# A change to a kernel

A Trainium2 kernel in Tile. Each change is traced through the code before it is run; then its result is given, and at the end why.

## The inputs

From the reference program:

~~~python
kernel_name = 'mk_perceiver_d1_seqx_r4_b5f8c8'
~~~

The reference program's inputs, by name, type and shape:

~~~text
x: float32 [64, 32, 256]
ctx_768: float32 [64, 257, 192]
L0_xattn_Wq: float32 [256, 256]
L0_xattn_bq: float32 [256]
L0_xattn_Wk: float32 [192, 256]
L0_xattn_bk: float32 [256]
L0_xattn_Wv: float32 [192, 256]
L0_xattn_bv: float32 [256]
L0_xattn_Wo: float32 [256, 256]
L0_xattn_bo: float32 [256]
L0_attn_W: float32 [256, 256]
L0_attn_proj: float32 [256]
L0_attn_concat_w: float32 [256, 512]
L0_attn_concat_b: float32 [256]
L0_ffn_Wg: float32 [8, 256]
L0_ffn_W1: float32 [8, 1024, 256]
L0_ffn_b1: float32 [8, 1024]
L0_ffn_Wo: float32 [256, 512]
L0_ffn_bo: float32 [256]
~~~

## The kernel

This version passes the check below. Parts that the changes do not touch are left out, as marked.

~~~python
from contextlib import ExitStack
import concourse.bass as bass
import concourse.tile as tile
from concourse.bass import ds
from concourse import mybir
from concourse.masks import make_identity
from concourse._compat import with_exitstack
F32 = mybir.dt.float32
F32R = mybir.dt.float32r
I32 = mybir.dt.int32
AF = mybir.ActivationFunctionType
ALU = mybir.AluOpType
AX = mybir.AxisListType
PSUM = bass.MemoryType.PSUM
DRAM = bass.MemoryType.DRAM
NK = 257
KP = 258
CLAMP = 10000.0
# ... lines 19 to 25 stand in the diff
    NT = NB // 4
    GB = min(16, NB)
    with ExitStack() as ctx:
        wp = ctx.enter_context(tc.tile_pool(name="s1w", bufs=1))
        cx = ctx.enter_context(tc.tile_pool(name="s1c", bufs=2))
        p2 = ctx.enter_context(tc.tile_pool(name="s1b", bufs=2))
        p3 = ctx.enter_context(tc.tile_pool(name="s1d", bufs=3))
        qp = ctx.enter_context(tc.tile_pool(name="s1q", bufs=2))
        dp = ctx.enter_context(tc.tile_pool(name="s1dr", bufs=1, space=DRAM))
        psL = ctx.enter_context(tc.tile_pool(name="psL", bufs=3, space=PSUM))
        psK = ctx.enter_context(tc.tile_pool(name="psK", bufs=2, space=PSUM))
        psP = ctx.enter_context(tc.tile_pool(name="psP", bufs=2, space=PSUM))
        psO = ctx.enter_context(tc.tile_pool(name="psO", bufs=1, space=PSUM))
        def split(shape, raw, name):
            h = wp.tile(shape, F32R, name=name + "h")
            l = wp.tile(shape, F32R, name=name + "l")
            V.tensor_copy(h, raw)
            V.tensor_tensor(l, raw, f32(h), ALU.subtract)
            return h, l
        raws = {}
        with tc.tile_pool(name="s1raw", bufs=1) as rp:
            W = {}
            for nm, src in (("wk", wk), ("wv", wv)):
# ... lines 49 to 68 left out
            bob = C["bob"]
# ... lines 70 to 101 left out
        xt, qd, qq = {}, {}, {}
        def lnq(gi):
            nt = GB // 4
            mv = p2.tile([128, nt, 2], F32, name="mv")
            for t in range(nt):
                xx = cx.tile([128, 256], F32, name="xx", bufs=10)
                nc.sync.dma_start(xx, x[gi * GB * 32 + t * 128: gi * GB * 32 + (t + 1) * 128])
                xt[gi * nt + t] = xx
                st = p2.tile([128, 6], F32, name="st")
                V.bn_stats(st, xx)
                V.bn_aggr(mv[:, t, :], st)
            rs = p2.tile([128, nt], F32, name="rs")
# ... lines 114 to 123 left out
            for t in range(nt):
                xx = xt[gi * nt + t]
                xn = p2.tile([128, 256], F32, name="xn")
# ... lines 127 to 149 left out
        def qblock(b):
            gi, o = b // GB, (b % GB) * 32
# ... lines 152 to 161 left out
        raw, ch = {}, {}
# ... lines 163 to 170 left out
        def ctxsplit(b2):
            r1, r2 = raw.pop(b2)
            t1 = cx.tile([128, 2, KP], F32R, name="t1")
            t2 = cx.tile([128, 2, KP], F32R, name="t2")
# ... lines 175 to 181 left out
        def kproj(b):
            t1, t2, t3 = (t[:, b % 2, :] for t in ch[b // 2])
            kh = p2.tile([128, 2, KP], F32R, name="kh")
            kl = p2.tile([128, 2, KP], F32R, name="kl")
            w1, w2 = W["wk1"], W["wk2"]
            for c in range(2):
                ps = psK.tile([128, 512], F32, name="kv")
                cs = slice(c * 128, c * 128 + 128)
                for i, (w, t) in enumerate(((w1[0], t1), (w1[1], t1), (w1[0], t2), (w2[0], t3), (w2[1], t3))):
                    T.matmul(ps[:, 0:KP], w[:, cs], t, start=i == 0, stop=i == 4)
                S.activation(kh[:, c], ps[:, 0:KP], AF.Identity, bias=bks[:, c:c + 1],
                             accum_out=kflag[:, b, c:c + 1])
                V.scalar_tensor_tensor(kl[:, c], ps[:, 0:KP], bks[:, c:c + 1], f32(kh[:, c]), ALU.add, ALU.subtract)
            kk[b] = (kh, kl)
        vv = {}
        def vproj(b):
            t1, t2, t3 = (t[:, b % 2, :] for t in ch[b // 2])
            w1, w2 = W["wv1"], W["wv2"]
            v = vts_[b % 3]
            ps = psK.tile([128, 512], F32, name="kv")
            for kt in range(2):
                ks = slice(kt * 128, kt * 128 + 128)
                for i, (t, w) in enumerate(((t1, w1[0]), (t1, w1[1]), (t2, w1[0]), (t3, w2[0]), (t3, w2[1]))):
# ... lines 205 to 211 stand in the diff
            mx = p3.tile([128, 4], F32, name="mx")
            nm = p3.tile([128, 4], F32, name="nm")
            P = p2.tile([128, 4, NK], F32, name="P")
            for g in range(4):
                c, r = g // 2, slice((g % 2) * 64, (g % 2) * 64 + 64)
                L = psL.tile([128, 512], F32, name="L")
                for i, (q, k) in enumerate(((qh, kh), (qh, kl), (ql, kh))):
# ... lines 219 to 225 stand in the diff
            P = pp.pop(b)
            v = vv.pop(b)
            i4 = b % 4
            if i4 == 0:
                oq["O"] = p2.tile([128, 4, 4, 16], F32, name="Ob")
# ... lines 231 to 233 left out
            for g2 in range(2):
                pt = psP.tile([128, 4, 128], F32, name="PT")
                for j in range(4):
                    T.transpose(pt[:, j], P[:, 2 * g2 + j // 2, (j % 2) * 128:(j % 2) * 128 + 128], ident)
                ps = p3.tile([128, 4, 128], F32, name="PTs")
                V.tensor_scalar(ps, pt, 1.0, None, ALU.min)
# ... lines 240 to 242 left out
            V.tensor_scalar(oq["t"][:, i4], P[:, :, 256], 1.0, None, ALU.min)
            V.tensor_copy(oq["s"][:, i4], po[:, :, 64])
            for h in range(4):
                r = slice(32 * h, 32 * h + 32)
                S.copy(oq["O"][r, i4], po[r, :, 16 * h:16 * h + 16])
            if i4 == 3:
                finish(b // 4)
        def finish(t4):
            O, s, t = oq["O"], oq["s"], oq["t"]
            rec = p2.tile([128, 4, 4], F32, name="rec")
            G.tensor_tensor(s, s, t, ALU.add)
            V.reciprocal(rec, s)
            tv = p2.tile([128, 4, 4, 16], F32, name="tv")
            G.tensor_tensor(tv, vtail[:, 4 * t4:4 * t4 + 4], t.unsqueeze(3).broadcast_to([128, 4, 4, 16]), ALU.mult)
            G.tensor_tensor(O, O, tv, ALU.add)
            On = p2.tile([128, 4, 2, 64], F32, name="On")
            for d in range(2):
                G.tensor_tensor(On[:, :, d].rearrange("p b (g e) -> p b g e", g=4), O,
                                rec.unsqueeze(3).broadcast_to([128, 4, 4, 16]), ALU.mult)
            pt = psP.tile([128, 4, 128], F32, name="PT")
            for i in range(4):
                T.transpose(pt[:, i], On[:, i].rearrange("p a b -> p (a b)"), ident)
            ot = p2.tile([128, 4, 4, 32], F32R, name="ot")
            pv_ = pt.rearrange("p b (h q) -> p h b q", h=4)
            S.copy(ot, pv_)
            V.tensor_tensor(ot[64:128], pv_[64:128], f32(ot[64:128]), ALU.subtract)
            px = psO.tile([128, 4, 65], F32, name="O")
            pxv = px.rearrange("p a b -> p (a b)")[:, 0:256]
            for h in range(4):
                lt = ot[:, h].rearrange("p b q -> p (b q)")
                T.matmul(pxv, lt, Wo[0][:, h], start=h == 0, stop=False)
                T.matmul(pxv, lt, Wo[1][:, h], start=False, stop=h == 3)
            xo = p2.tile([128, 256], F32, name="xo")
# ... lines 276 to 281 stand in the diff
        ctxsplit(0)
        qblock(0)
        kproj(0)
        vproj(0)
# ... lines 286 to 291 stand in the diff
                ctxsplit(b // 2 + 1)
                qblock(b + 2)
            if b < NB:
                logits(b)
            if b + 1 < NB:
# ... lines 297 to 299 left out
            if b + 1 < NB:
                vproj(b + 1)
        fl = p2.tile([128, 2], F32, name="fl")
        V.tensor_reduce(fl[:, 0:1], kflag, AX.XY, ALU.add)
        V.tensor_reduce(fl[:, 1:2], qflag, AX.XY, ALU.add)
        ok = p2.tile([128, 2], F32, name="ok")
        V.tensor_tensor(ok, fl, fl, ALU.is_equal)
        pf = psO.tile([128, 4, 65], F32, name="O")
        T.matmul(pf[0:1, 0, 0:2], C["one"], ok, start=True, stop=True)
        V.tensor_reduce(C["nok"], pf[0:1, 0, 0:2], AX.X, ALU.add)
        V.tensor_copy(C["noki"], C["nok"])
def uniform(tc, C, x, ctxT, wvt, wo, x1d):
    nc = tc.nc
    V, T = nc.vector, nc.tensor
    n = nc.values_load(C["noki"][0:1, 0:1], min_val=0, max_val=256)
    with tc.If(n < 256):
        with ExitStack() as ctx:
            p = ctx.enter_context(tc.tile_pool(name="un", bufs=1))
            p2 = ctx.enter_context(tc.tile_pool(name="un2", bufs=2))
            ps = ctx.enter_context(tc.tile_pool(name="unp", bufs=1, space=PSUM))
# ... lines 320 to 335 left out
            pt = ps.tile([64, 4, 64], F32, name="pt")
# ... lines 337 to 344 left out
            V.tensor_tensor(r, po, C["bob"][0:64], ALU.add)
            rd = dr.tile([64, 256], F32, name="rd")
            nc.sync.dma_start(rd, r)
            for i in range(16):
                xx = p2.tile([128, 256], F32, name="xx")
                rr = p2.tile([128, 256], F32, name="rr")
                nc.sync.dma_start(xx, x[i * 128:i * 128 + 128])
                for b in range(4):
                    nc.sync.dma_start(rr[32 * b:32 * b + 32], rd[4 * i + b:4 * i + b + 1].broadcast_to([32, 256]))
                V.tensor_tensor(xx, xx, rr, ALU.add)
                nc.sync.dma_start(x1d[i * 128:i * 128 + 128], xx)
def consts(tc, pool):
    nc = tc.nc
    ident = pool.tile([128, 128], F32, name="ident")
    make_identity(nc, ident)
    mask4 = pool.tile([128, 4], F32, name="mask4")
    nc.vector.tensor_reduce(mask4, ident.rearrange("p (s h d) -> p h s d", s=2, h=4), AX.XY, ALU.add)
    one = pool.tile([128, 1], F32, name="one")
    nc.gpsimd.memset(one, 1.0)
    bob = pool.tile([128, 256], F32, name="bob")
    nok = pool.tile([1, 1], F32, name="nok")
    noki = pool.tile([1, 1], I32, name="noki")
    return {"ident": ident, "mask4": mask4, "one": one, "bob": bob, "nok": nok, "noki": noki}
BF = mybir.dt.bfloat16
U32 = mybir.dt.uint32
E = 8
NTOK = 2048
# ... lines 372 to 377 stand in the diff
    ve = pool.tile(shape, F32, name="rs_v")
    t = pool.tile(shape, F32, name="rs_t")
    G.tensor_scalar(ve, var, EPS, None, ALU.add)
    G.tensor_tensor(out, ve, half.broadcast_to(shape), ALU.pow)
    G.tensor_tensor(t, out, out, ALU.mult)
# ... lines 383 to 392 stand in the diff
        xs = C["xs"]
        gb = dp.tile([2 * NTOK + 1 + 128 * NSLOT, 512], F32, name="gb")
        x2d = dp.tile([NTOK, 256], F32, name="x2d")
        W1h = big.tile([128, 2, 2, E * 512], F32R, name="W1h")
# ... lines 397 to 406 stand in the diff
    with ExitStack() as ctx:
# ... lines 408 to 424 stand in the diff
                V.tensor_tensor(l[:, i:i + 2], r, f32(h[:, i:i + 2]), ALU.subtract)
            return h, l
        Wh, Wl = wsplit(w2, 2, "w2")
        Ch, Cl = wsplit(cwt, 4, "cw")
        pj = wp.tile([128, 2], F32, name="pj")
# ... lines 430 to 437 stand in the diff
        G.memset(half, -0.5)
        ones = wp.tile([128, 128], BF, name="ones")
        G.memset(ones, 1.0)
        tri = wp.tile([128, 128], BF, name="tri")
        G.affine_select(tri, ones, pattern=[[1, 128]], base=-1, channel_multiplier=-1,
# ... lines 443 to 462 stand in the diff
        G.iota(ebase, pattern=[[NTOK, E]], base=0, channel_multiplier=0, allow_small_or_imprecise_dtypes=True)
        tokid = wp.tile([128, 16, 2], F32, name="tokid")
        G.iota(tokid, pattern=[[128, 16], [NTOK, 2]], base=0, channel_multiplier=1, allow_small_or_imprecise_dtypes=True)
        Lb = [wp.tile([128, 2, 64], F32, name=f"Lb{i}") for i in range(2)]
        BD = [wp.tile([128, 2, 2, 64], F32, name=f"BD{i}") for i in range(2)]
# ... lines 468 to 537 stand in the diff
            at = p1.tile([128, 2, 128], F32, name="at")
            S.copy(at, pa)
# ... lines 540 to 578 stand in the diff
                    T.transpose(pt[:, c, u], rows[u][0][:, c * 128:(c + 1) * 128], ident)
            xg = p1.tile([128, 2, 2, 128], F32, name="xg")
            S.copy(xg, pt)
            pg = psC.tile([128, 2, E], F32, name="G")
            for u in range(2):
                for c in range(2):
                    T.matmul(pg[:, u], xg[:, c, u], wg[:, c], start=c == 0, stop=c == 1)
            mg = p2.tile([128, 2], F32, name="mg")
            V.tensor_reduce(mg, pg, AX.X, ALU.max)
# ... lines 588 to 632 stand in the diff
            iu = p2.tile([128, 2, 2], U32, name="iu")
            V.tensor_copy(iu, ix)
            for u in range(2):
                for k in range(2):
                    i = G.indirect_dma_start(xs[:, :], bass.IndirectOffsetOnAxis(iu[:, u, k:k + 1], 0),
                                             rows[u][k], None).ins
                    if sc_insts:
# ... lines 640 to 658 stand in the diff
        V.tensor_copy(ni, n)
        V.tensor_scalar(ni, ni, 7, None, ALU.logical_shift_right)
        V.tensor_copy(n, ni)
        le = p1.tile([1, E, E], F32, name="le")
        G.memset(le, 1.0)
        G.affine_select(le, le, pattern=[[1, E], [-1, E]], base=0, channel_multiplier=0,
                        compare_op=ALU.is_ge, fill=0.0)
        V.tensor_tensor(le, le, n.unsqueeze(1).broadcast_to([1, E, E]), ALU.mult)
        cum = p1.tile([1, E], F32, name="cum")
        V.tensor_reduce(cum, le, AX.X, ALU.add)
        si = p1.tile([1, NSLOT], F32, name="si")
        G.iota(si, pattern=[[1, NSLOT]], base=0, channel_multiplier=0, allow_small_or_imprecise_dtypes=True)
        ge = p1.tile([1, NSLOT, E], F32, name="ge")
        V.tensor_tensor(ge, si.unsqueeze(2).broadcast_to([1, NSLOT, E]), cum.unsqueeze(1).broadcast_to([1, NSLOT, E]),
                        ALU.is_ge)
        ef = p1.tile([1, NSLOT], F32, name="ef")
        V.tensor_reduce(ef, ge, AX.X, ALU.add)
        V.tensor_tensor(ge, ge, n.unsqueeze(1).broadcast_to([1, NSLOT, E]), ALU.mult)
        of = p1.tile([1, NSLOT], F32, name="of")
        V.tensor_reduce(of, ge, AX.X, ALU.add)
        V.tensor_tensor(of, si, of, ALU.subtract)
        V.scalar_tensor_tensor(of, ef, 16.0, of, ALU.mult, ALU.add)
        V.tensor_scalar(of, of, 128.0, float(E * NTOK), ALU.mult, ALU.min)
        V.tensor_scalar(ef, ef, float(E - 1), 512.0, ALU.min, ALU.mult)
        V.tensor_copy(ei[:, 0, 0:NSLOT], ef)
        V.tensor_copy(ei[:, 1, 0:NSLOT], of)
def slots(tc, C, W1h, W1l, b1, ei, xs, gb):
    nc = tc.nc
    V, S, G, T = nc.vector, nc.scalar, nc.gpsimd, nc.tensor
    ident = C["ident"]
    with ExitStack() as ctx:
        wp = ctx.enter_context(tc.tile_pool(name="s3w", bufs=1))
        p2 = ctx.enter_context(tc.tile_pool(name="s3b", bufs=2))
        p3 = ctx.enter_context(tc.tile_pool(name="s3c", bufs=3))
        psT = ctx.enter_context(tc.tile_pool(name="psT3", bufs=2, space=PSUM))
        psH = ctx.enter_context(tc.tile_pool(name="psH3", bufs=6, space=PSUM))
        dummy = wp.tile([128, NSLOT], F32, name="dummy")
        G.iota(dummy, pattern=[[128, NSLOT]], base=2 * NTOK + 1, channel_multiplier=1, allow_small_or_imprecise_dtypes=True)
        b1s = wp.tile([128, 2, E * 512], F32, name="b1s")
        for h in (1, 0):
            nc.scalar.dma_start(b1s[:, h], b1[h:h + 1].broadcast_to([128, E * 512]))
        sc = []
        pend = {}
        def fetch(s):
            r0 = nc.sync.value_load(ei[0:1, 1, s:s + 1], min_val=0, max_val=E * NTOK)
            xr = p3.tile([128, ROW], F32, name="xr", bufs=4)
            nc.sync.dma_start(xr, xs[ds(r0, 128), :])
# ... lines 706 to 717 stand in the diff
            xh = p2.tile([128, 2, 128], F32R, name="xh")
# ... lines 719 to 724 stand in the diff
                k = 0
                for a, w in ((xh, W1h), (xh, W1l), (xl, W1h)):
                    for c in range(2):
                        T.matmul(ph, a[:, c], w[:, c, h, ds(eo, 512)], start=k == 0, stop=k == 5)
                        k += 1
                hs = p2.tile([128, 512], F32, name=f"hs{h}")
                V.tensor_tensor(hs, ph, b1s[:, h, ds(eo, 512)], ALU.add)
                hh.append(hs)
# ... lines 733 to 749 stand in the diff
    with ExitStack() as ctx:
        wp = ctx.enter_context(tc.tile_pool(name="s4w", bufs=1))
        p2 = ctx.enter_context(tc.tile_pool(name="s4b", bufs=2))
        p3 = ctx.enter_context(tc.tile_pool(name="s4c", bufs=3))
        psT = ctx.enter_context(tc.tile_pool(name="psT4", bufs=3, space=PSUM))
        psO = ctx.enter_context(tc.tile_pool(name="psO4", bufs=3, space=PSUM))
        raw = wp.tile([128, 4, 256], F32, name="wor")
        nc.scalar.dma_start(raw, wot.rearrange("(c p) n -> p c n", p=128))
        Oh = wp.tile([128, 4, 256], F32R, name="Oh")
# ... lines 759 to 773 stand in the diff
            V.scalar_tensor_tensor(gs, g2, cc[:, j, 1:2], t, ALU.mult, ALU.add)
            pt = psT.tile([128, 4, 128], F32, name="T")
            for c in range(4):
                T.transpose(pt[:, c], gs[:, c * 128:(c + 1) * 128], ident)
            gh = p2.tile([128, 4, 128], F32R, name="gh")
# ... lines 779 to 784 stand in the diff
                for c in range(4):
                    T.matmul(po, a[:, c], w[:, c], start=k == 0, stop=k == 11)
                    k += 1
# ... lines 788 to 816 stand in the diff
    import numpy as np
    c = np.zeros((192, 64, KP), np.float32)
    c[:, :, :NK] = i["ctx_768"].transpose(2, 0, 1)
    wv = i["L0_xattn_Wv"]
    wo = i["L0_xattn_Wo"].reshape(4, 4, 16, 256).transpose(0, 2, 1, 3).reshape(64, 4, 256)
    return {
        "x": i["x"].reshape(NTOK, 256),
        "ctxT": c,
        "wq": i["L0_xattn_Wq"],
        "wk": i["L0_xattn_Wk"],
        "wv": wv,
        "wvt": wv.reshape(192, 4, 4, 16).transpose(0, 2, 1, 3).reshape(192, 256),
        "wo": np.concatenate([wo, wo], 0),
        "bq": i["L0_xattn_bq"],
        "bk": i["L0_xattn_bk"],
        "bv": i["L0_xattn_bv"].reshape(4, 4, 16).transpose(0, 2, 1).reshape(64, 4),
        "bo": i["L0_xattn_bo"],
        "w2": i["L0_attn_W"],
        "proj": i["L0_attn_proj"],
# ... lines 836 to 842 stand in the diff
    }
def kernel(**inputs):
    import numpy as np
    import concourse.bacc as bacc
    from concourse.bass_utils import run_bass_kernel_spmd
    nc = bacc.Bacc("TRN2", target_bir_lowering=False, num_devices=1)
    laid = _layout({k: np.asarray(v) for k, v in inputs.items()})
    arrays, args = {}, []
    for name in _INS:
        a = np.ascontiguousarray(laid[name])
# ... lines 853 to 859 stand in the diff
~~~

## The check

Each version is built for the chip and then run in the instruction-level simulator with its race detector on. The run must end, and the outputs must be finite and agree with the reference within bounds. A version can fail by a data race, a semaphore race, a deadlock, NaN or inf, wrong values, a read of memory that it has not written, or a refusal by the build. The simulator fills memory that was never written with NaN and refuses most reads of bytes that still belong to an earlier tile. Tile gives a tile its slot at its first write; tiles of one tag take their slots in the order in which the code first writes them, while other ready work may be reordered; a deadlock over slots is found when the kernel is built.

## Change 1, to the kernel above

~~~diff
--- before.py
+++ after.py
@@ -19,7 +19,7 @@
 EPS = 1e-5
 def f32(ap):
     return ap.bitcast(F32)
-def stage1(tc, C, x, ctxT, wq, wk, wv, wvt, wo, bq, bk, bv, bo, x1d, NB):
+def stage1(tc, C, x, ctxT, wq, wk, wv, wvt, wo, bq, bk, bv, bo, w1t, x1d, NB):
     nc = tc.nc
     V, S, G, T = nc.vector, nc.scalar, nc.gpsimd, nc.tensor
     ident, mask4 = C["ident"], C["mask4"]
@@ -205,7 +205,7 @@
                     T.matmul(ps[:, kt * 256:kt * 256 + 256], t[:, ks], w, start=i == 0, stop=i == 4)
             S.copy(v[:, :, :, 0:64], ps.rearrange("p (t g d) -> p t g d", t=2, g=4))
             vv[b] = v
-        pp = {}
+        pp, last = {}, {}
         def logits(b):
             kh, kl = kk.pop(b)
             qh, ql = qd.pop(b)
@@ -219,7 +219,7 @@
                     T.matmul(L[:, 0:KP], q[c][r], k[r, c], start=i == 0, stop=i == 2)
                 V.tensor_scalar(L[:, 0:NK], L[:, 0:NK], -CLAMP, -CLAMP, ALU.max, ALU.max, accum_out=mx[:, g:g + 1])
                 V.tensor_scalar(nm[:, g:g + 1], mx[:, g:g + 1], CLAMP, -1.0, ALU.min, ALU.mult)
-                S.activation(P[:, g], L[:, 0:NK], AF.Exp, bias=nm[:, g:g + 1])
+                last["exp"] = S.activation(P[:, g], L[:, 0:NK], AF.Exp, bias=nm[:, g:g + 1])
             pp[b] = P
         oq = {}
         def pv(b):
@@ -276,6 +276,8 @@
             V.tensor_tensor(xo, pxv, xt.pop(t4), ALU.add)
             nc.sync.dma_start(x1d[t4 * 128:(t4 + 1) * 128], xo)
         NB2 = NB // 2
+        fill = fill_rows(tc, wp, C)
+        w1 = split_w1(tc, C, wp, w1t)
         load(0)
         load(1)
         lnq(0)
@@ -286,6 +288,10 @@
         for b in range(NB + 1):
             if b % 2 == 0 and b // 2 + 2 < NB2:
                 load(b // 2 + 2)
+            if 8 <= b:
+                fill(b - 8, last["exp"])
+            if b < NB:
+                w1(b)
             if b % GB == GB - 6 and b // GB + 1 < NB // GB:
                 lnq(b // GB + 1)
             if b % 2 == 0 and b // 2 + 1 < NB2:
@@ -372,6 +378,10 @@
 NSLOT = 39
 ROW = 257
 NEG = -3.4028234663852886e38
+def follow(tc, late, early):
+    tc.add_manual_dep(late.ins, early.ins.name,
+                      mybir.DependencyInfo(mybir.DependencyClass.Sync, mybir.DependencyReason.SCHED_ONLY),
+                      reason="leaves the memory to the loads that are needed first")
 def rstd(nc, pool, out, var, half):
     G = nc.gpsimd
     shape = list(var.shape)
@@ -383,10 +393,21 @@
     G.tensor_tensor(t, t, ve, ALU.mult)
     G.tensor_scalar(t, t, -0.5, 1.5, ALU.mult, ALU.add)
     G.tensor_tensor(out, out, t, ALU.mult)
-def stage23(tc, C, x1d, w2, proj, cwt, cb, wgt, w1t, b1, wot, bo2, out):
+def split_w1(tc, C, pool, w1t):
     nc = tc.nc
-    V, S, G, T = nc.vector, nc.scalar, nc.gpsimd, nc.tensor
-    ident = C["ident"]
+    n = 256
+    def step(b):
+        sl = slice(b * n, b * n + n)
+        raw = pool.tile([128, n], F32, name="w1r", bufs=3)
+        h = pool.tile([128, n], F32R, name="w1h", bufs=3)
+        l = pool.tile([128, n], F32R, name="w1l", bufs=3)
+        nc.sync.dma_start(raw, w1t[:, sl])
+        nc.vector.tensor_copy(h, raw)
+        nc.gpsimd.tensor_tensor(l, raw, f32(h), ALU.subtract)
+        nc.sync.dma_start(f32(C["w1hd"][:, sl]), f32(h))
+        nc.sync.dma_start(f32(C["w1ld"][:, sl]), f32(l))
+    return step
+def stage23(tc, C, x1d, w2, proj, cwt, cb, wgt, b1, wot, bo2, out):
     with ExitStack() as ctx:
         big = ctx.enter_context(tc.tile_pool(name="big", bufs=1))
         dp = ctx.enter_context(tc.tile_pool(name="s3dr", bufs=1, space=DRAM))
@@ -397,10 +418,10 @@
         W1l = big.tile([128, 2, 2, E * 512], F32R, name="W1l")
         cc = big.tile([128, 16, 2], F32, name="cc")
         ei = big.tile([1, 2, NSLOT + 1], I32, name="ei")
-        gate(tc, C, x1d, w2, proj, cwt, cb, wgt, w1t, bo2, W1h, W1l, cc, ei, xs, x2d)
+        gate(tc, C, x1d, w2, proj, cwt, cb, wgt, W1h, W1l, cc, ei, xs, x2d)
         slots(tc, C, W1h, W1l, b1, ei, xs, gb)
-        combine(tc, C, wot, gb, cc, x2d, out)
-def gate(tc, C, x1d, w2, proj, cwt, cb, wgt, w1t, bo2, W1h, W1l, cc, ei, xs, x2d):
+        combine(tc, C, wot, bo2, gb, cc, x2d, out)
+def gate(tc, C, x1d, w2, proj, cwt, cb, wgt, W1h, W1l, cc, ei, xs, x2d):
     nc = tc.nc
     V, S, G, T = nc.vector, nc.scalar, nc.gpsimd, nc.tensor
     ident = C["ident"]
@@ -408,17 +429,16 @@
         wp = ctx.enter_context(tc.tile_pool(name="s2w", bufs=1))
         p1 = ctx.enter_context(tc.tile_pool(name="s2a", bufs=1))
         p2 = ctx.enter_context(tc.tile_pool(name="s2b", bufs=2))
+        p3 = ctx.enter_context(tc.tile_pool(name="s2c", bufs=3))
         psT = ctx.enter_context(tc.tile_pool(name="psT", bufs=2, space=PSUM))
         psA = ctx.enter_context(tc.tile_pool(name="psA", bufs=2, space=PSUM))
         psB = ctx.enter_context(tc.tile_pool(name="psB", bufs=2, space=PSUM))
-        psC = ctx.enter_context(tc.tile_pool(name="psC", bufs=1, space=PSUM))
+        psC = ctx.enter_context(tc.tile_pool(name="psC", bufs=2, space=PSUM))
         def wsplit(src, n, name):
-            raw = p2.tile([128, 512], F32, name="wraw")
             h = wp.tile([128, n, 256], F32R, name=name + "h")
             l = wp.tile([128, n, 256], F32R, name=name + "l")
             for i in range(0, n, 2):
-                if i:
-                    raw = p2.tile([128, 512], F32, name="wraw")
+                raw = p1.tile([128, 512], F32, name="wraw")
                 r = raw.rearrange("p (c n) -> p c n", c=2)
                 nc.scalar.dma_start(r, src[i * 128:(i + 2) * 128].rearrange("(c p) n -> p c n", p=128))
                 V.tensor_copy(h[:, i:i + 2], r)
@@ -430,8 +450,6 @@
         nc.scalar.dma_start(pj, proj.rearrange("(c p) -> p c", p=128))
         cbb = wp.tile([128, 256], F32, name="cbb")
         nc.scalar.dma_start(cbb, cb.rearrange("(o n) -> o n", o=1).broadcast_to([128, 256]))
-        bob = wp.tile([128, 256], F32, name="bob2")
-        nc.scalar.dma_start(bob, bo2.rearrange("(o n) -> o n", o=1).broadcast_to([128, 256]))
         wg = wp.tile([128, 2, E], F32, name="wg")
         nc.scalar.dma_start(wg, wgt.rearrange("(c p) e -> p c e", p=128))
         half = wp.tile([128, 1], F32, name="half")
@@ -443,20 +461,16 @@
                         compare_op=ALU.is_ge, fill=0.0)
         mf = wp.tile([128, 64], F32, name="mf")
         G.memset(mf, 1.0)
+        late = wp.tile([128, 1], F32, name="late")
+        G.memset(late, 1.0)
         for b in range(2):
             r = slice(64 * b, 64 * b + 64)
             G.affine_select(mf[r], mf[r], pattern=[[-1, 64]], base=-1, channel_multiplier=1,
                             compare_op=ALU.is_ge, fill=0.0)
+            G.affine_select(late[r], late[r], pattern=[[0, 1]], base=-2, channel_multiplier=1,
+                            compare_op=ALU.is_ge, fill=0.0)
         caus = wp.tile([128, 64], I32, name="caus")
         V.tensor_copy(caus, mf)
-        t2 = wp.tile([128, 1], I32, name="t2")
-        t2f = wp.tile([128, 1], F32, name="t2f")
-        G.memset(t2f, 1.0)
-        for b in range(2):
-            r = slice(64 * b, 64 * b + 64)
-            G.affine_select(t2f[r], t2f[r], pattern=[[0, 1]], base=1, channel_multiplier=-1,
-                            compare_op=ALU.is_ge, fill=0.0)
-        V.tensor_copy(t2, t2f)
         w8 = wp.tile([128, E], F32, name="w8")
         G.iota(w8, pattern=[[-1, E]], base=E, channel_multiplier=0, allow_small_or_imprecise_dtypes=True)
         ebase = wp.tile([128, E], F32, name="ebase")
@@ -468,70 +482,90 @@
         for i in range(2):
             G.memset(Lb[i], NEG)
             G.memset(BD[i], 0.0)
-        macc = [wp.tile([128, E], F32, name=f"macc{i}") for i in range(17)]
-        G.memset(macc[0], 0.0)
+        macc = wp.tile([128, 17, E], BF, name="macc")
+        G.memset(macc[:, 0], 0.0)
         x1v = x1d.rearrange("(t q) c -> t q c", q=32)
-        def split_w1(i):
-            c, h, q = i // 8, (i // 4) % 2, i % 4
-            raw = p2.tile([128, 1024], F32, name="w1raw", bufs=1)
-            sl = slice(q * 1024, q * 1024 + 1024)
-            nc.sync.dma_start(raw, w1t[:, c, h, sl])
-            S.copy(W1h[:, c, h, sl], raw)
-            G.tensor_tensor(W1l[:, c, h, sl], raw, f32(W1h[:, c, h, sl]), ALU.subtract)
         sc_insts = []
-        def group(gi):
-            x1 = p2.tile([128, 2, 256], F32, name="x1")
-            for b in range(2):
-                q0 = 4 * gi + b
-                nc.sync.dma_start(x1[64 * b:64 * b + 64], x1v[:, q0:q0 + 3:2, :])
+        X = {}
+        def norm(xx, xn):
             mv = p2.tile([128, 2, 2], F32, name="mv")
             for u in range(2):
                 st = p2.tile([128, 6], F32, name="st")
-                V.bn_stats(st, x1[:, u])
+                V.bn_stats(st, xx[:, u])
                 V.bn_aggr(mv[:, u], st)
             rs = p2.tile([128, 2], F32, name="rs")
             rstd(nc, p2, rs, mv[:, :, 1], half)
-            xn = p2.tile([128, 2, 256], F32, name="xn")
             for u in range(2):
-                V.tensor_scalar(xn[:, u], x1[:, u], mv[:, u, 0:1], rs[:, u:u + 1], ALU.subtract, ALU.mult)
+                V.tensor_scalar(xn[u], xx[:, u], mv[:, u, 0:1], rs[:, u:u + 1], ALU.subtract, ALU.mult)
+        dp = ctx.enter_context(tc.tile_pool(name="s2dr", bufs=1, space=DRAM))
+        ed = dp.tile([2, 32, 256], F32, name="ed")
+        def first_steps():
+            e1 = p1.tile([64, 256], F32, name="e1")
+            nc.scalar.dma_start(e1, x1d[0:64])
+            st = p1.tile([64, 6], F32, name="est")
+            mv = p1.tile([64, 2], F32, name="emv")
+            rs = p1.tile([64, 1], F32, name="ers")
+            V.bn_stats(st, e1)
+            V.bn_aggr(mv, st)
+            rstd(nc, p1, rs, mv[:, 1:2], half[0:64])
+            early = p1.tile([64, 256], F32, name="early")
+            V.tensor_scalar(early, e1, mv[:, 0:1], rs, ALU.subtract, ALU.mult)
+            V.tensor_tensor(early, early, e1, ALU.add)
+            nc.scalar.dma_start(ed.rearrange("t q c -> (t q) c"), early)
+        def s_load(g):
+            x1 = p3.tile([128, 2, 256], F32, name="x1")
+            for b in range(2):
+                q0 = 4 * g + b
+                nc.sync.dma_start(x1[64 * b:64 * b + 64], x1v[:, q0:q0 + 3:2, :])
+            X[g] = {"x1": x1}
+        def s_norm(g):
+            d = X[g]
+            xn = p3.tile([128, 2, 256], F32, name="xn")
+            norm(d["x1"], [xn[:, u] for u in range(2)])
+            for b in range(2):
+                q0 = 4 * g + b
+                nc.scalar.dma_start(d["x1"][64 * b:64 * b + 2], ed[:, q0:q0 + 3:2, :])
             pt = psT.tile([128, 2, 2, 128], F32, name="T")
             for c in range(2):
                 for u in range(2):
                     T.transpose(pt[:, c, u], xn[:, u, c * 128:(c + 1) * 128], ident)
-            xh = p1.tile([128, 2, 2, 128], F32R, name="xh")
-            xl = p1.tile([128, 2, 2, 128], F32R, name="xl")
+            xh = p3.tile([128, 2, 2, 128], F32R, name="xh")
+            xl = p3.tile([128, 2, 2, 128], F32R, name="xl")
             S.copy(xh, pt)
-            V.tensor_tensor(xl, pt, f32(xh), ALU.subtract)
+            i = V.tensor_tensor(xl, pt, f32(xh), ALU.subtract)
+            d.update(xn=xn, xh=xh, xl=xl, split=i)
+        def s_score(g):
+            d = X[g]
             ph = psA.tile([128, 2, 256], F32, name="A")
             for m in range(2):
                 k = 0
-                for a, w in ((xh, Wh), (xh, Wl), (xl, Wh)):
+                for a, w in ((d["xh"], Wh), (d["xh"], Wl), (d["xl"], Wh)):
                     for c in range(2):
                         T.matmul(ph[:, m], w[:, c, m * 128:(m + 1) * 128], a[:, c].rearrange("p u t -> p (u t)"),
                                  start=k == 0, stop=k == 5)
                         k += 1
-            hp = p1.tile([128, 2, 256], F32, name="hp")
+            hp = p2.tile([128, 2, 256], F32, name="hp")
             S.activation(hp, ph, AF.Tanh)
             sc = psB.tile([128, 2, 2, 64], F32, name="B")
             for m in range(2):
                 T.matmul(sc.rearrange("p u b t -> p (u b t)"), pj[:, m:m + 1].broadcast_to([128, 128]), hp[:, m],
                          start=m == 0, stop=m == 1)
-            L, A = Lb[gi % 2], BD[gi % 2]
+            L, A = Lb[g % 2], BD[g % 2]
             for b in range(2):
                 r = slice(64 * b, 64 * b + 64)
                 V.copy_predicated(L[r], caus[r].unsqueeze(1).broadcast_to([64, 2, 64]), sc[r, :, b])
             mx = p2.tile([128, 2], F32, name="mx")
-            V.tensor_reduce(mx, L, AX.X, ALU.max)
-            V.tensor_scalar(mx, mx, -1.0, None, ALU.mult)
+            V.tensor_reduce(mx, L, AX.X, ALU.max, negate=True)
             ex = p2.tile([128, 2, 64], F32, name="ex")
             sm = p2.tile([128, 2], F32, name="sm")
             for u in range(2):
                 S.activation(ex[:, u], L[:, u], AF.Exp, bias=mx[:, u:u + 1], accum_out=sm[:, u:u + 1])
-            rc = p2.tile([128, 2], F32, name="rc")
-            V.reciprocal(rc, sm)
+            V.reciprocal(sm, sm)
             for b in range(2):
                 r = slice(64 * b, 64 * b + 64)
-                V.tensor_tensor(A[r, :, b], ex[r], rc[r].unsqueeze(2).broadcast_to([64, 2, 64]), ALU.mult)
+                V.tensor_tensor(A[r, :, b], ex[r], sm[r].unsqueeze(2).broadcast_to([64, 2, 64]), ALU.mult)
+        def s_context(g):
+            d, A = X[g], BD[g % 2]
             pa = psB.tile([128, 2, 128], F32, name="B")
             for u in range(2):
                 T.transpose(pa[:, u], A[:, u].rearrange("p b s -> p (b s)"), ident)
@@ -540,39 +574,35 @@
             pc = psT.tile([128, 2, 2, 128], F32, name="T")
             for c in range(2):
                 for u in range(2):
-                    T.matmul(pc[:, c, u], xn[:, u, c * 128:(c + 1) * 128], at[:, u], start=True, stop=True)
-            chh = p1.tile([128, 2, 2, 128], F32R, name="chh")
-            cl = p1.tile([128, 2, 2, 128], F32R, name="cl")
+                    T.matmul(pc[:, c, u], d["xn"][:, u, c * 128:(c + 1) * 128], at[:, u], start=True, stop=True)
+            chh = p2.tile([128, 2, 2, 128], F32R, name="chh")
+            cl = p2.tile([128, 2, 2, 128], F32R, name="cl")
             S.copy(chh, pc)
             V.tensor_tensor(cl, pc, f32(chh), ALU.subtract)
+            d.update(ch=chh, cl=cl)
+        def s_concat(g):
+            d = X[g]
             po = psA.tile([128, 2, 256], F32, name="A")
             for u in range(2):
                 k = 0
-                for src, o in (((xh, xl), 0), ((chh, cl), 2)):
+                for src, o in (((d["xh"], d["xl"]), 0), ((d["ch"], d["cl"]), 2)):
                     for a, w in ((0, Ch), (0, Cl), (1, Ch)):
                         for c in range(2):
                             T.matmul(po[:, u], src[a][:, c, u], w[:, o + c], start=k == 0, stop=k == 11)
                             k += 1
             th = p1.tile([128, 2, 256], F32, name="th")
             V.tensor_tensor(th, po, cbb.unsqueeze(1).broadcast_to([128, 2, 256]), ALU.add)
-            S.activation(th, th, AF.Tanh)
+            S.activation(th, th, AF.Tanh, scale=late[:, 0:1])
+            G.tensor_tensor(d["x1"], d["x1"], th, ALU.add)
+            nc.sync.dma_start(x2d[256 * g:256 * g + 256].rearrange("(u p) c -> p u c", p=128), d["x1"])
+        def s_gate(g):
+            d = X[g]
+            rows = [[p2.tile([128, ROW], F32, name=f"row{u}{k}") for k in range(2)] for u in range(2)]
+            norm(d["x1"], [rows[u][0][:, 0:256] for u in range(2)])
             for u in range(2):
-                V.copy_predicated(th[:, u], t2.broadcast_to([128, 256]), xn[:, u])
-            x2 = x1
-            V.tensor_tensor(x2, x1, th, ALU.add)
-            mv = p2.tile([128, 2, 2], F32, name="mv")
-            for u in range(2):
-                st = p2.tile([128, 6], F32, name="st")
-                V.bn_stats(st, x2[:, u])
-                V.bn_aggr(mv[:, u], st)
-            rs = p2.tile([128, 2], F32, name="rs")
-            rstd(nc, p2, rs, mv[:, :, 1], half)
-            rows = [[p2.tile([128, ROW], F32, name=f"row{u}{k}") for k in range(2)] for u in range(2)]
-            for u in range(2):
-                V.tensor_scalar(rows[u][0][:, 0:256], x2[:, u], mv[:, u, 0:1], rs[:, u:u + 1], ALU.subtract, ALU.mult)
                 S.copy(rows[u][1][:, 0:256], rows[u][0][:, 0:256])
                 for k in range(2):
-                    G.tensor_copy(rows[u][k][:, 256:257], tokid[:, 2 * gi + u, k:k + 1])
+                    G.tensor_copy(rows[u][k][:, 256:257], tokid[:, 2 * g + u, k:k + 1])
             pt = psT.tile([128, 2, 2, 128], F32, name="T")
             for c in range(2):
                 for u in range(2):
@@ -588,45 +618,45 @@
             p = p2.tile([128, 2, E], F32, name="p")
             V.tensor_tensor(p, pg, mg.unsqueeze(2).broadcast_to([128, 2, E]), ALU.subtract)
             S.activation(p, p, AF.Exp)
+            d.update(rows=rows, p=p)
+        def s_route(g):
+            d = X.pop(g)
+            p, rows, j = d["p"], d["rows"], 2 * g
+            b8 = [128, 2, E]
+            tv = p2.tile([128, 2, 2], F32, name="tv")
             sg = p2.tile([128, 2], F32, name="sg")
             V.tensor_reduce(sg, p, AX.X, ALU.add)
             V.reciprocal(sg, sg)
-            V.tensor_tensor(p, p, sg.unsqueeze(2).broadcast_to([128, 2, E]), ALU.mult)
+            V.tensor_tensor(p, p, sg.unsqueeze(2).broadcast_to(b8), ALU.mult)
             oh = p2.tile([128, 2, 2, E], F32, name="oh")
-            tv = p2.tile([128, 2, 2], F32, name="tv")
-            w8b = w8.unsqueeze(1).broadcast_to([128, 2, E])
+            w8b = w8.unsqueeze(1).broadcast_to(b8)
             pk = p
             for k in range(2):
                 V.tensor_reduce(tv[:, :, k], pk, AX.X, ALU.max)
-                cand = p2.tile([128, 2, E], F32, name="cand")
-                V.tensor_tensor(cand, pk, tv[:, :, k].unsqueeze(2).broadcast_to([128, 2, E]), ALU.is_equal)
+                cand = p2.tile(b8, F32, name="cand")
+                V.tensor_tensor(cand, pk, tv[:, :, k].unsqueeze(2).broadcast_to(b8), ALU.is_equal)
                 V.tensor_tensor(cand, cand, w8b, ALU.mult)
                 r = p2.tile([128, 2], F32, name="r")
                 V.tensor_reduce(r, cand, AX.X, ALU.max)
-                V.tensor_tensor(oh[:, :, k], cand, r.unsqueeze(2).broadcast_to([128, 2, E]), ALU.is_equal)
+                V.tensor_tensor(oh[:, :, k], cand, r.unsqueeze(2).broadcast_to(b8), ALU.is_equal)
                 if k == 0:
-                    p2_ = p2.tile([128, 2, E], F32, name="p2_")
-                    V.scalar_tensor_tensor(p2_, oh[:, :, 0], -2.0, p, ALU.mult, ALU.add)
-                    pk = p2_
+                    pk = p2.tile(b8, F32, name="pk")
+                    V.scalar_tensor_tensor(pk, oh[:, :, 0], -2.0, p, ALU.mult, ALU.add)
             sk = p2.tile([128, 2], F32, name="sk")
             V.tensor_tensor(sk, tv[:, :, 0], tv[:, :, 1], ALU.add)
             V.tensor_scalar(sk, sk, 1e-9, None, ALU.add)
             V.reciprocal(sk, sk)
-            j = 2 * gi
             V.tensor_tensor(cc[:, j:j + 2], tv, sk.unsqueeze(2).broadcast_to([128, 2, 2]), ALU.mult)
-            M = p2.tile([128, 2, E], F32, name="M")
+            M = p2.tile(b8, BF, name="M")
             V.tensor_tensor(M, oh[:, :, 0], oh[:, :, 1], ALU.add)
-            Mb = p2.tile([128, 2, E], BF, name="Mb")
-            Ab = p2.tile([128, 2, E], BF, name="Ab")
-            V.tensor_copy(Mb, M)
             for u in range(2):
-                V.tensor_copy(Ab[:, u], macc[j + u])
-                V.tensor_tensor(macc[j + u + 1], macc[j + u], M[:, u], ALU.add)
-            pr = psC.tile([128, 2, E], F32, name="G")
-            T.matmul(pr.rearrange("p u e -> p (u e)"), tri, Mb.rearrange("p u e -> p (u e)"), start=True, stop=False)
-            T.matmul(pr.rearrange("p u e -> p (u e)"), ones, Ab.rearrange("p u e -> p (u e)"), start=False, stop=True)
-            R = p2.tile([128, 2, E], F32, name="R")
-            V.tensor_tensor(R, pr, ebase.unsqueeze(1).broadcast_to([128, 2, E]), ALU.add)
+                V.tensor_tensor(macc[:, j + u + 1], macc[:, j + u], M[:, u], ALU.add)
+            pr = psC.tile(b8, F32, name="G")
+            T.matmul(pr.rearrange("p u e -> p (u e)"), tri, M.rearrange("p u e -> p (u e)"), start=True, stop=False)
+            T.matmul(pr.rearrange("p u e -> p (u e)"), ones, macc[:, j:j + 2].rearrange("p u e -> p (u e)"),
+                     start=False, stop=True)
+            R = p2.tile(b8, F32, name="R")
+            V.tensor_tensor(R, pr, ebase.unsqueeze(1).broadcast_to(b8), ALU.add)
             V.tensor_tensor(oh, oh, R.unsqueeze(2).broadcast_to([128, 2, 2, E]), ALU.mult)
             ix = p2.tile([128, 2, 2], F32, name="ix")
             V.tensor_reduce(ix, oh, AX.X, ALU.add)
@@ -640,19 +670,27 @@
                         tc.declare_no_dep(i, group="scatter", reason="the rows written are all different")
                     tc.add_to_no_dep_group("scatter", i)
                     sc_insts.append(i)
-            cs = p2.tile([128, 2], F32, name="cs")
-            V.tensor_reduce(cs, cc[:, j:j + 2], AX.X, ALU.add)
-            for u in range(2):
-                V.scalar_tensor_tensor(x2[:, u], bob, cs[:, u:u + 1], x2[:, u], ALU.mult, ALU.add)
-            nc.sync.dma_start(x2d[256 * gi:256 * gi + 256].rearrange("(u p) c -> p u c", p=128), x2)
-        for gi in range(8):
-            split_w1(2 * gi)
-            split_w1(2 * gi + 1)
-            group(gi)
-        Ab = p2.tile([128, E], BF, name="Abf")
-        V.tensor_copy(Ab, macc[16])
+        loads = [(W, D, c, h, q) for q in range(4) for c in range(2) for h in range(2)
+                 for W, D in ((W1h, "w1hd"), (W1l, "w1ld"))]
+        NG = 8
+        s_load(0)
+        first_steps()
+        s_load(1)
+        stages = (s_route, s_concat, s_gate, s_score, s_context, s_norm)
+        lag = (3, 2, 2, 1, 1, 0)
+        for i in range(NG + 3):
+            if i >= 1 and i + 1 < NG:
+                s_load(i + 1)
+            for f, k in zip(stages, lag):
+                if 0 <= i - k < NG:
+                    f(i - k)
+            if i < NG:
+                for W, D, c, h, q in loads[4 * i:4 * i + 4]:
+                    o = (c * 2 + h) * E * 512 + q * 1024
+                    w = nc.sync.dma_start(f32(W[:, c, h, q * 1024:q * 1024 + 1024]), f32(C[D][:, o:o + 1024]))
+                    follow(tc, w, X[i]["split"])
         pr = psC.tile([128, 2, E], F32, name="G")
-        T.matmul(pr[:, 0], ones, Ab, start=True, stop=True)
+        T.matmul(pr[:, 0], ones, macc[:, 16], start=True, stop=True)
         n = p1.tile([1, E], F32, name="n")
         V.tensor_scalar(n, pr[0:1, 0], 127.0, None, ALU.add)
         ni = p1.tile([1, E], I32, name="ni")
@@ -706,12 +744,9 @@
             pend[s] = xr
         for s in range(3):
             fetch(s)
-        for s in range(NSLOT):
-            if s + 3 < NSLOT:
-                fetch(s + 3)
+        xt = {}
+        def prep(s):
             xr = pend.pop(s)
-            eo = nc.values_load(ei[0:1, 0, s:s + 1], engines=(mybir.EngineType.PE, mybir.EngineType.DVE),
-                                min_val=0, max_val=(E - 1) * 512)
             pt = psT.tile([128, 2, 128], F32, name="T")
             for c in range(2):
                 T.transpose(pt[:, c], xr[:, c * 128:(c + 1) * 128], ident)
@@ -719,6 +754,21 @@
             xl = p2.tile([128, 2, 128], F32R, name="xl")
             S.copy(xh, pt)
             V.tensor_tensor(xl, pt, f32(xh), ALU.subtract)
+            di = p3.tile([128, 1], F32, name="di")
+            V.scalar_tensor_tensor(di, xr[:, 256:257], 0.0, dummy[:, s:s + 1], ALU.is_lt, ALU.mult)
+            V.tensor_tensor(di, di, xr[:, 256:257], ALU.add)
+            du = p3.tile([128, 1], U32, name="du")
+            V.tensor_copy(du, di)
+            xt[s] = (xh, xl, du)
+        prep(0)
+        for s in range(NSLOT):
+            if s + 3 < NSLOT:
+                fetch(s + 3)
+            if s + 1 < NSLOT:
+                prep(s + 1)
+            eo = nc.values_load(ei[0:1, 0, s:s + 1], engines=(mybir.EngineType.PE, mybir.EngineType.DVE),
+                                min_val=0, max_val=(E - 1) * 512)
+            xh, xl, du = xt.pop(s)
             hh = []
             for h in (1, 0):
                 ph = psH.tile([128, 512], F32, name="H")
@@ -733,17 +783,12 @@
             S.activation(hh[0], hh[0], AF.Sigmoid)
             g = p3.tile([128, 512], F32, name="g")
             G.tensor_tensor(g, hh[1], hh[0], ALU.mult)
-            di = p3.tile([128, 1], F32, name="di")
-            V.scalar_tensor_tensor(di, xr[:, 256:257], 0.0, dummy[:, s:s + 1], ALU.is_lt, ALU.mult)
-            V.tensor_tensor(di, di, xr[:, 256:257], ALU.add)
-            du = p3.tile([128, 1], U32, name="du")
-            V.tensor_copy(du, di)
             i = G.indirect_dma_start(gb[:, :], bass.IndirectOffsetOnAxis(du, 0), g, None).ins
             if sc:
                 tc.declare_no_dep(i, group="scatter_g", reason="the rows that are read later are all different")
             tc.add_to_no_dep_group("scatter_g", i)
             sc.append(i)
-def combine(tc, C, wot, gb, cc, x2d, out):
+def combine(tc, C, wot, bo2, gb, cc, x2d, out):
     nc = tc.nc
     V, S, G, T = nc.vector, nc.scalar, nc.gpsimd, nc.tensor
     ident = C["ident"]
@@ -759,15 +804,18 @@
         Ol = wp.tile([128, 4, 256], F32R, name="Ol")
         V.tensor_copy(Oh, raw)
         V.tensor_tensor(Ol, raw, f32(Oh), ALU.subtract)
+        bob = wp.tile([128, 256], F32, name="bob2")
+        nc.scalar.dma_start(bob, bo2.rearrange("(o n) -> o n", o=1).broadcast_to([128, 256]))
+        cs = wp.tile([128, 16], F32, name="cs")
+        V.tensor_reduce(cs, cc, AX.X, ALU.add)
         ov = out.rearrange("(t q) c -> q t c", q=32)
-        for j in range(16):
+        st = {}
+        def prep(j):
             g1 = p3.tile([128, 512], F32, name="g1")
             g2 = p3.tile([128, 512], F32, name="g2")
-            x2 = p3.tile([128, 256], F32, name="x2")
             r = slice(128 * j, 128 * j + 128)
             nc.sync.dma_start(g1, gb[r])
             nc.scalar.dma_start(g2, gb[NTOK + 128 * j:NTOK + 128 * j + 128])
-            nc.sync.dma_start(x2, x2d[r])
             t = p2.tile([128, 512], F32, name="t")
             S.activation(t, g1, AF.Copy, scale=cc[:, j, 0:1])
             gs = p2.tile([128, 512], F32, name="gs")
@@ -779,6 +827,17 @@
             gl = p2.tile([128, 4, 128], F32R, name="gl")
             S.copy(gh, pt)
             V.tensor_tensor(gl, pt, f32(gh), ALU.subtract)
+            st[j] = (gh, gl)
+        prep(0)
+        for j in range(16):
+            if j < 15:
+                prep(j + 1)
+            x2 = p3.tile([128, 256], F32, name="x2")
+            nc.sync.dma_start(x2, x2d[128 * j:128 * j + 128])
+            bo = p2.tile([128, 256], F32, name="bo")
+            G.tensor_scalar(bo, bob, cs[:, j:j + 1], None, ALU.mult)
+            G.tensor_tensor(x2, x2, bo, ALU.add)
+            gh, gl = st.pop(j)
             po = psO.tile([128, 256], F32, name="O")
             k = 0
             for a, w in ((gh, Oh), (gh, Ol), (gl, Oh)):
@@ -788,29 +847,37 @@
             o = p3.tile([128, 256], F32, name="o")
             V.tensor_tensor(o, po, x2, ALU.add)
             for b in range(2):
-                nc.sync.dma_start(ov[2 * j + b], o[64 * b:64 * b + 64])
-def fill(tc, pool, C, dp):
+                nc.gpsimd.dma_start(ov[2 * j + b], o[64 * b:64 * b + 64])
+def fill_rows(tc, pool, C):
     nc = tc.nc
-    xs = dp.tile([E * NTOK + 128, ROW], F32, name="xs")
+    xs = C["xs"]
     z = pool.tile([128, 4, ROW], F32, name="zrows")
     nc.vector.memset(z, 0.0)
     nc.vector.memset(z[:, :, 256:257], -1.0)
-    for i in range(E * NTOK // 512):
-        nc.gpsimd.dma_start(xs[512 * i:512 * i + 512].rearrange("(p a) c -> p (a c)", p=128),
-                            z.rearrange("p a c -> p (a c)"))
-    nc.gpsimd.dma_start(xs[E * NTOK:], z[:, 0])
-    C["xs"] = xs
+    n = E * NTOK // 512
+    def step(i, after):
+        if i < n:
+            d = nc.sync.dma_start(xs[512 * i:512 * i + 512].rearrange("(p a) c -> p (a c)", p=128),
+                                  z.rearrange("p a c -> p (a c)"))
+        elif i == n:
+            d = nc.sync.dma_start(xs[E * NTOK:], z[:, 0])
+        else:
+            return
+        follow(tc, d, after)
+    return step
 @with_exitstack
 def kernel_body(ctx: ExitStack, tc: tile.TileContext, x, ctxT, wq, wk, wv, wvt, wo, bq, bk, bv, bo,
                           w2, proj, cwt, cb, wgt, w1t, b1, wot, bo2, out):
     cp = ctx.enter_context(tc.tile_pool(name="const", bufs=1))
     dp = ctx.enter_context(tc.tile_pool(name="cdr", bufs=1, space=DRAM))
     C = consts(tc, cp)
-    fill(tc, cp, C, dp)
+    C["xs"] = dp.tile([E * NTOK + 128, ROW], F32, name="xs")
+    for n in ("w1hd", "w1ld"):
+        C[n] = dp.tile([128, 4 * E * 512], F32R, name=n)
     x1d = dp.tile([NTOK, 256], F32, name="x1d")
-    stage1(tc, C, x, ctxT, wq, wk, wv, wvt, wo, bq, bk, bv, bo, x1d, 64)
+    stage1(tc, C, x, ctxT, wq, wk, wv, wvt, wo, bq, bk, bv, bo, w1t, x1d, 64)
     uniform(tc, C, x, ctxT, wvt, wo, x1d)
-    stage23(tc, C, x1d, w2, proj, cwt, cb, wgt, w1t, b1, wot, bo2, out)
+    stage23(tc, C, x1d, w2, proj, cwt, cb, wgt, b1, wot, bo2, out)
 _INS = ["x", "ctxT", "wq", "wk", "wv", "wvt", "wo", "bq", "bk", "bv", "bo",
         "w2", "proj", "cwt", "cb", "wgt", "w1t", "b1", "wot", "bo2"]
 def _layout(i):
@@ -836,7 +903,7 @@
         "cwt": i["L0_attn_concat_w"].T,
         "cb": i["L0_attn_concat_b"],
         "wgt": i["L0_ffn_Wg"].T,
-        "w1t": i["L0_ffn_W1"].reshape(E, 2, 512, 2, 128).transpose(4, 3, 1, 0, 2).reshape(128, 2, 2, E * 512),
+        "w1t": i["L0_ffn_W1"].reshape(E, 2, 512, 2, 128).transpose(4, 3, 1, 0, 2).reshape(128, 4 * E * 512),
         "b1": i["L0_ffn_b1"].reshape(E, 2, 512).transpose(1, 0, 2).reshape(2, E * 512),
         "wot": i["L0_ffn_Wo"].T,
         "bo2": i["L0_ffn_bo"],
@@ -853,7 +920,7 @@
         arrays[f"in_{name}_dram"] = a
         args.append(nc.dram_tensor(f"in_{name}_dram", a.shape, mybir.dt.from_np(a.dtype), kind="ExternalInput").ap())
     args.append(nc.dram_tensor("out_0_dram", (NTOK, 256), F32, kind="ExternalOutput").ap())
-    with tile.TileContext(nc) as tc:
+    with tile.TileContext(nc, schedule_with_timeline_sim=True) as tc:
         kernel_body(tc, *args)
     r = run_bass_kernel_spmd(nc, [arrays], core_ids=[0])
     return r.results[0]["out_0_dram"].reshape(64, 32, 256)
~~~

### Trace

1. The hunks, in order.
- `stage1` gains `w1t`; `last["exp"]` keeps the newest Exp.
- The `b` loop calls `fill(b - 8, last["exp"])` and `w1(b)`; `follow` adds a manual edge.
- `split_w1` stages the halves through `w1r`, `w1h`, `w1l` (`bufs=3`, pool `s1w`) into DRAM `w1hd`, `w1ld`.
- `gate`: new pool `s2c` (3 bufs), `psC` 1 to 2, `wraw` to `p1`, `late` replaces `t2`, `macc` becomes one bf16 tile.
- `group` is split into stages; `first_steps` writes DRAM `ed`; DMAs fill `W1h`, `W1l`.
- `slots` gets `prep`; `combine` gets `bob`, `cs`, `prep` and a GpSimd store.
- `fill_rows` moves `zrows` into `s1w` and issues from sync.
- `w1t` is flattened; `schedule_with_timeline_sim=True` is set.

2. Are `w1hd` and `w1ld` complete? Trips b=0..63 write columns 256b..256b+255, so 16384 = `4 * E * 512` in all. The flat offset is `(c*2+h)*4096`, which equals `o` without its `q` term. `loads` has 32 entries, four per trip for i=0..7, so all are issued.

3. The fill. With `n` = 32, trips b=8..39 write 512 rows each, b=40 writes the last 128, and later trips return. `logits(7)` has set `last["exp"]` before b=8. Each edge points to an instruction traced earlier, and the fill DMAs only read `zrows` and write DRAM `xs`, which no Exp waits for, so it forms no cycle.

4. Stage 1 space. `zrows` is 4112 B and only moves. The new staging is 3 tags × 3 × 1024 = 9216 B. The other tiles are left out, so no total can be formed.

5. The `W1h`/`W1l` loads. The lines are `nc.sync.dma_start(f32(W[:, c, h, ...]), f32(C[D][...]))`. The Trainium skill (DMA: Bandwidth & Descriptors) says a float32r destination always casts and that casting is GpSimd-only. Here both sides are viewed as F32, so nothing casts. The source bytes come from `tensor_copy` into an F32R tile, or from the GpSimd subtract, as the old `W1l` line did. Whether the builder accepts an F32R matmul operand written through an F32 view, the Trainium skill does not say.

6. PSUM in `gate`. `psT`, `psA`, `psB` and `psC` each have one tag and 2 bufs, one bank per tile: 8 of 8 banks. Every PSUM tile is written and read within one stage.

7. SBUF during `gate`, per partition, against about 208 KiB.
- `big`: 2 × 65536 + `cc` 128 + `ei` 320 = 131520.
- `const`: 512 + 1024 + four small tiles at 32 = 1664, with `zrows` gone.
- `s2w`: `w2` halves 4096, `cw` halves 8192, `cbb` 1024, `Lb` 1024, `BD` 2048, `ones`, `tri`, `mf`, `caus` 1024, `macc` 288, small tiles about 400 = 18100.
- `s2c`: four tags × 3 × 2048 = 24576.
- `s2a`: `wraw` 2048, `e1` and `early` 2048, `at` 1024, `th` 2048, `xg` 2048, `le`, `ge`, `si`, `ef`, `of` about 2000, small about 300 = 11500.
- `s2b`: `hp`, `chh`, `cl` 12288, rows 4 × 2 × 1056 = 8448, `ex` 1024, about 22 small tags near 2500 = 24300.
- The total is about 211700, roughly 1.1 KB under the limit.

The old version held `w1raw` 4096, `wraw` 4096, `zrows` 4112 and `bob2` 1024, which are freed or halved. The margin is thin but positive on the printed tiles.

8. Slots across stages.
- `x1(g)` is loaded in trip g-1 and last read by `s_gate(g)` in trip g+2. `s_load(i+1)` is traced at the head of trip i and needs the slot of `x1(i-2)`, whose readers are traced later in trip i.
- At i=2, `x1(3)` needs `x1(0)`. Its readers `s_concat(0)` and `s_gate(0)` need `xh(0)`, `ch(0)`, `th`, rows and PSUM slots, none of which depends on `x1(3)`.
- The store to `x2d` shares the sync queue, but ready work may be reordered. The load is placed after the release, so no cycle forms.
- The W loads of trip i follow `split(i)`.
- `xh(g)` lives from trip g to g+2, and `s_concat(i-2)` comes before `s_norm(i)`, so 3 slots suffice.
- `rows(g)` and `p(g)` are written in g+2 and read first thing in g+3, within 2 slots.
- `X[i]` exists for i<8, since `s_route` pops i-3.

9. `Lb` and `BD` go by parity. `s_score(g)` and `s_context(g)` run in the same trip in that order, so `A` is read before g+2 rewrites it.

10. The first two time steps. The old `t2` is 1 where `1 - p >= 0`, rows 0 and 1 of each half, giving `x1 + xn`. `late` is 1 where `p - 2 >= 0`, the complement under the same indexing as `mf`, so `tanh(0) = 0` on those rows.
- Row `t*32+q` of `x1d` makes rows 0..63 the steps t=0,1. `ed[t, q]` holds `norm(x) + x`.
- The DMA writes `ed[:, q0:q0+3:2]`, shape [2,2,256], into partitions 64b and 64b+1. At g=7, b=1 it takes q=29,31, in range.
- It is traced after `norm` read `x1`, and tile tracking orders it. `first_steps` is traced before `s_norm(0)`.

Row 0 has no causal entry: `L` stays `NEG`, the negated max is +FLT_MAX, the sum is 0, Exp gives 1 and `sm` = 64. `th` is finite, and 0 × finite is 0.

11. `rstd` tags in `p1` are `rs_v` and `rs_t`, one buf each, used once. `half[0:64]` matches shape [64,1] and start partition 0.

12. bf16 `macc`. Each partition counts at most 16 per expert, exact in bf16. `macc[:, j:j+2]` at g=7 is rows 14 and 15, both written; row 16 is written before the final matmul. The add is elementwise, not a reduction. Both matmul operands are bf16 and the output is fp32. `negate=True` stands in for the removed multiply by -1; its signature is not printed.

13. The bias. `x2d` now holds `x1 + th`, and `combine` adds `bob * cs[:, j]`. `cs` reduces `cc` [128,16,2] to [128,16], matching tile j = 2g+u. All GpSimd operands are in SBUF. `s_gate` normalises the value before the bias, as the old code did.

14. `slots`. `prep(s+1)` runs beside matmuls on s, so two `xh`/`xl` are live with 2 bufs, and two `du` with 3. `fetch(s+3)` finds s+1 and s+2 pending plus itself, within 4 bufs. At s=38 nothing is fetched or prepared.

15. `combine`. `gh(j)` and `gh(j+1)` fit 2 bufs. Tag `bo` is new, 1024 B twice. The GpSimd store copies F32 to F32 into disjoint rows of `ov`.

16. Weighing. No fault follows from the printed lines. The open risks, in order, are a build refusal (the 1.1 KB margin, the F32 view of `W1h`, the `follow` arguments), then a slot deadlock on `x1`. The riskiest new access is the `ed` overwrite of `x1`. It is closed by being traced after `norm(d["x1"], ...)` and before `G.tensor_tensor(d["x1"], d["x1"], th, ALU.add)` on the same tile. The version is expected to pass.

Verdict before the run: it passes the check (chance of passing: 66 in 100).

### Result

The version passed the check.

## Why change 1 passed

A near version was refused by the build:

~~~text
ValueError: only gpsimd can initiate dmas that cast (dtypes that differ, or float32r to float32r), but attempted to cast in_=AP(tensor=Tile(name='w1h_345', shape=VecI64([128, 256]), dtype=dt.float32r, base_partition=0, manual_sbuf_range=None, manual_base_name=None, donated_from=None), offset=0, ap=[[256, 128], [1, 256]], const_val=None, runtime_checks=(), dep_tracking_offset=None) to out=AP(tensor=Tile(name='w1hd_73', shape=VecI64([128, 16384]), dtype=dt.float32r, base_partition=0, manual_sbuf_range=None, manual_base_name=None, donated_from=None), offset=0, ap=[[16384, 128], [1, 256]], const_val=None, runtime_checks=(), dep_tracking_offset=None)
[cut]
~~~

From that version to this one (the hunks that bear on the fault; 7 others are left out):

~~~diff
--- before.py
+++ after.py
@@ -401,6 +405,6 @@
         nc.vector.tensor_copy(h, raw)
         nc.gpsimd.tensor_tensor(l, raw, f32(h), ALU.subtract)
-        nc.sync.dma_start(C["w1hd"][:, sl], h)
-        nc.sync.dma_start(C["w1ld"][:, sl], l)
+        nc.sync.dma_start(f32(C["w1hd"][:, sl]), f32(h))
+        nc.sync.dma_start(f32(C["w1ld"][:, sl]), f32(l))
     return step
 def stage23(tc, C, x1d, w2, proj, cwt, cb, wgt, b1, wot, bo2, out):
@@ -682,5 +688,6 @@
                 for W, D, c, h, q in loads[4 * i:4 * i + 4]:
                     o = (c * 2 + h) * E * 512 + q * 1024
-                    nc.sync.dma_start(W[:, c, h, q * 1024:q * 1024 + 1024], C[D][:, o:o + 1024])
+                    w = nc.sync.dma_start(f32(W[:, c, h, q * 1024:q * 1024 + 1024]), f32(C[D][:, o:o + 1024]))
+                    follow(tc, w, X[i]["split"])
         pr = psC.tile([128, 2, E], F32, name="G")
         T.matmul(pr[:, 0], ones, macc[:, 16], start=True, stop=True)
~~~

The change moves float32r halves through DMAs issued from the sync queue, and the build could most easily have refused those. The Trainium skill (DMA: Bandwidth & Descriptors) says that a float32r source is read as float32, so a float32r destination always casts, and that only GpSimd may issue a casting DMA. The message states the same rule: "only gpsimd can initiate dmas that cast (dtypes that differ, or float32r to float32r)".

The refused version had `nc.sync.dma_start(C["w1hd"][:, sl], h)`. The message names `w1h_345` [128, 256] as source and `w1hd_73` [128, 16384] as destination, both float32r. The passing version writes `nc.sync.dma_start(f32(C["w1hd"][:, sl]), f32(h))`. Both ends are F32 views, so nothing casts, and the bytes that `tensor_copy` wrote into `h` move unchanged.

The `w1ld` store and the reload into `W1h` and `W1l` in `gate` lacked the views too. The same rule would likely have refused them next (not run). The kernel before the change had no such DMA, because `S.copy` and `G.tensor_tensor` wrote `W1h` and `W1l` directly in SBUF. The pass comes from the simulator; a chip run is not shown.

The trace in hindsight. The forecast was right. Step 5 decided it, with the right rule, but it quoted only the reloads; the refused line was the store in `split_w1`, which no step checked for a cast.

Step 7 is too high in one estimate, "about 22 small tags near 2500": the printed small `p2` tags of `gate` number 20 and take about 1730 B at 2 bufs with 32 B padding. The 211700 total rested on such estimates. Step 4 rested on left-out tiles, step 12 on an unprinted signature.

The result settles the space margin, the F32 view of `W1h`, `follow`, `negate=True` and the `x1` slots.

To carry over. When a change moves float32r tiles by DMA from the sync or scalar queue, check every such DMA, stores as well as loads, for dtypes that differ or a float32r destination. An F32 view on both ends avoids the cast that only GpSimd may issue.
